# A change to a kernel

A Trainium2 kernel in raw Bass. Each change is traced through the code before it is run; then its result is given, and at the end why.

## The inputs

The reference program's inputs, by name, type and shape:

~~~text
x: float32 [6250, 64]
src: int32 [200000]
dst: int32 [200000]
edge_attr_32: float32 [200000, 32]
edge_weight: float32 [200000]
L0_gnn_pw1: float32 [64, 64]
L0_gnn_pb1: float32 [64]
L0_gnn_pw2: float32 [64, 64]
L0_gnn_pb2: float32 [64]
L0_gnn_fw1: float32 [64, 64]
L0_gnn_fb1: float32 [64]
L0_gnn_fw2: float32 [64, 64]
L0_gnn_fb2: float32 [64]
L0_gnn_cw1: float32 [128, 64]
L0_gnn_cb1: float32 [64]
L0_gnn_cw2: float32 [64, 1]
L0_gnn_cb2: float32 [1]
L0_gnn_ow1: float32 [64, 64]
L0_gnn_ob1: float32 [64]
L0_gnn_ow2: float32 [64, 64]
L0_gnn_ob2: float32 [64]
L1_gnn_W_m1: float32 [160, 80]
L1_gnn_b_m1: float32 [80]
L1_gnn_W_m2: float32 [80, 64]
L1_gnn_b_m2: float32 [64]
L1_gnn_W_c1: float32 [128, 96]
L1_gnn_b_c1: float32 [96]
L1_gnn_W_c2: float32 [96, 64]
L1_gnn_b_c2: float32 [64]
L2_gnn_W1: float32 [64, 64]
L2_gnn_b1: float32 [64]
L2_gnn_gamma1: float32 [64]
L2_gnn_beta1: float32 [64]
L2_gnn_W2: float32 [64, 64]
L2_gnn_b2: float32 [64]
L2_gnn_gamma2: float32 [64]
L2_gnn_beta2: float32 [64]
L3_gnn_W1_1: float32 [64, 64]
L3_gnn_W2_1: float32 [64, 64]
L3_gnn_W1_2: float32 [64, 64]
L3_gnn_W2_2: float32 [64, 64]
~~~

## The kernel

This version passes the check below. Parts that the changes do not touch are left out, as marked.

~~~python
from contextlib import ExitStack
import concourse.bass as bass
from concourse import mybir
F32 = mybir.dt.float32
I32 = mybir.dt.int32
BF16 = mybir.dt.bfloat16
F16 = mybir.dt.float16
ALU = mybir.AluOpType
ACT = mybir.ActivationFunctionType
AX = mybir.AxisListType.X
P = 128
N = 6250
E = 200000
D = 64
DE = 32
NT = -(-N // P)
NP = NT * P
WIN = 64
NW = NP + WIN
J = 4
GE = J * P
U = 4
NG = -(-E // (GE * U)) * U
# ... lines 24 to 27 left out
CH = 512
NCH = -(-NP // CH)
# ... lines 30 to 37 left out
class Plan:
    def __init__(self, dense, win, exact, tiles):
        self.dense, self.win, self.exact, self.tiles = dense, win, exact, tiles
        self.quarters = tiles // dense
        self.batch = 4 * dense
        self.width = NT * win
# ... lines 44 to 51 stand in the diff
    return bass.ds(start, size)
def bc(ap, shape):
    return ap.to_broadcast(shape)
class Memory:
    def __init__(self, nc, ctx):
        def sb(name, shape, dt=F32):
            return ctx.enter_context(nc.sbuf_tensor(name, shape, dt))
        self.big = sb("node_arrays", [P, 6 * NW])
        self.C, self.E, self.A, self.D, self.B, self.F = (self.big[:, k * NW:(k + 1) * NW] for k in range(6))
        self.CE, self.AD, self.DBF = self.big[:, 0:2 * NW], self.big[:, 2 * NW:4 * NW], self.big[:, 3 * NW:6 * NW]
# ... lines 62 to 64 left out
        self.dstrel = sb("target_in_window", [P, NG, J])
        self.nodeid = sb("window_node_ids", [WIN, NG])
        self.base_i = sb("window_base", [1, NG], I32)
        self.tile_i = sb("tile_window_base", [1, max(L2_PLAN.tiles, L3_PLAN.tiles)], I32)
        self.onehot = sb("onehot", [P, 2, J, WIN])
# ... lines 70 to 74 left out
        self.ident = sb("identity", [P, P])
# ... lines 76 to 84 left out
        self.ps = [ctx.enter_context(nc.psum_tensor(f"bank{k}", [P, CH], F32)) for k in range(8)]
        self.H = self.F[:, 0:NT * D].rearrange("p (t f) -> p t f", f=D)
        self.TAB = self.F[:, NW // 2:NW // 2 + NT * D].rearrange("p (t f) -> p t f", f=D)
    def carve(self, region, sizes):
        out, at = [], 0
# ... lines 90 to 102 left out
class Chain:
    def __init__(self, eng, sem):
        self.eng, self.sem, self.n = eng, sem, 0
    def __call__(self, ins):
        self.n += 1
        ins.then_inc(self.sem, 1)
        self.eng.wait_ge(self.sem, self.n)
class Stage:
    def __init__(self, nc, name):
        self.nc, self.name, self.all, self.kept = nc, name, [], []
        self.ctx = ExitStack()
    def sem(self, name):
        s = self.ctx.enter_context(self.nc.semaphore(f"{self.name}_{name}"))
        self.all.append(s)
        return s
# ... lines 118 to 121 left out
    def close(self):
        kept = sorted(s.num for s in self.kept)
        if kept:
            self.nc.gpsimd.dma_reset(range(kept[0], kept[-1] + 1))
        for s in self.all:
            self.nc.gpsimd.sem_clear(s)
        self.nc.all_engine_barrier()
        self.ctx.close()
def rows_of(table, cols):
    return table[0:NP, cols[0]:cols[1]].rearrange("(t p) f -> p t f", p=P)
def setup(nc, m, w, ins, dr):
    st = Stage(nc, "setup")
    loads, consts, idz, mins, sent, back, dve = (
        st.sem(n) for n in ("loads", "consts", "ident_zero", "mins", "sent", "back", "dve"))
    rows_in, zero_out = st.sem("rows_in"), st.sem("zero_out")
    per = NG // 98
    rows = m.A[0:98, 0:per * GE].bitcast(I32).rearrange("p (c e) -> p c e", e=GE)
# ... lines 139 to 141 left out
    T = NG * J // 98
# ... lines 143 to 147 left out
    far = m.C[0:1, 4096:4099]
# ... lines 149 to 219 left out
    def __init__(self, nc, m, st, scratch):
        self.nc, self.m, self.scratch = nc, m, scratch
        self.chain, self.var, self.std, self.h = (st.sem(n) for n in ("ln_dve", "ln_var", "ln_std", "ln_h"))
        self.turned, self.stored = st.sem("h_turned"), st.sem("hT_stored")
    def vector(self, v):
        nc, m = self.nc, self.m
        step = Chain(v, self.chain)
        mean, var, std, rstd = (m.stat[:, k, :] for k in range(4))
        scr = self.scratch[:, 0:NT * D].rearrange("p (t f) -> p t f", f=D)
        wide = [P, NT, D]
        step(nc.vector.tensor_reduce(out=mean, in_=m.x[:], axis=AX, op=ALU.add))
# ... lines 231 to 233 left out
        step(nc.vector.tensor_reduce(out=var, in_=scr, axis=AX, op=ALU.add))
# ... lines 235 to 260 left out
    step(nc.vector.scalar_tensor_tensor(out=x, in0=k, scalar=-TWO_PI_HI, in1=x, op0=ALU.mult, op1=ALU.add))
    step(nc.vector.scalar_tensor_tensor(out=x, in0=k, scalar=-TWO_PI_LO, in1=x, op0=ALU.mult, op1=ALU.add))
    return nc.vector.tensor_scalar(x, x, PI_BELOW, -PI_BELOW, ALU.min, ALU.max)
def load_windows(nc, m, sp, ins, dr, sem, n_sem):
    sp.dma_start(m.dstrel[:].bitcast(I32), ins["dst_t"].rearrange("p (g j) -> p g j", j=J)).then_inc(sem, 16)
    sp.dma_start(m.D[:, 0:NG], bc(dr["base_f"], [P, NG])).then_inc(sem, 16)
    sp.dma_start(m.base_i[:], dr["base_i"]).then_inc(sem, 16)
# ... lines 268 to 273 left out
    st = Stage(nc, name + "_win")
    landed, dve = st.sem("landed"), st.sem("dve")
    with nc.Block() as block:
        @block.sync
        def _(sp):
            load_windows(nc, m, sp, ins, dr, landed, 3)
            sp.wait_ge(landed, 48)
        @block.vector
        def _(v):
            step = Chain(v, dve)
            for z in zero:
                step(nc.vector.memset(z, 0.0))
            finish_windows(nc, m, v, step, landed)
# ... lines 287 to 289 left out
        st = Stage(nc, name)
        one_round(st)
        st.close()
        st = Stage(nc, name + "_shift")
# ... lines 294 to 306 left out
    def __init__(self, st, name):
        self.s = st.sem(name)
    def start(self, eng):
        eng.sem_inc(self.s, AHEAD)
    def done(self, eng, g, back=0):
# ... lines 312 to 316 left out
    def __init__(self, i, u, back, per=U, first=0):
        k = u - back
        self.q = i * per + k
        self.g = self.q + first if first else self.q
        self.u, self.b = k % U, k % 2
        self.turn = i * (per // U) + k // U
        self.first = first
# ... lines 324 to 327 left out
    def tiles(self, first=0, n=J):
# ... lines 329 to 340 left out
def gather_program(nc, m, pool, rows, table, idx_set, used, gathered, turns, groups=NG):
# ... lines 342 to 355 left out
def first_ids(nc, m, act, idx_set, first=0):
# ... lines 357 to 369 left out
    for k, source in enumerate(sources):
        last = nc.vector.tensor_copy(m.near[:, k, :], source[:, g.tiles(0, U * J)])
# ... lines 372 to 375 left out
    _, values = nc.values_load_multi_w_load_instructions(
        row[0:1, ds(first, n)], engines=[eng.engine], min_val=0, max_val=N,
        skip_runtime_bounds_check_because=IN_BOUNDS)
# ... lines 379 to 382 left out
    st = Stage(nc, "l0n")
    ln = Nodes(nc, m, st, m.D)
# ... lines 385 to 455 left out
        def _(sp):
            sp.wait_ge(nmd, 2 * NCH)
            sp.dma_start(rows_of(dr["tab0"], (2 * D, 3 * D)), ab3[:, :, 0:D]).then_inc(out, 16)
            sp.dma_start(rows_of(dr["tgt0"], (0, D)), ab3[:, :, D:P]).then_inc(out, 16)
            sp.wait_ge(trig, 1)
            sp.dma_start(rows_of(dr["tab0"], (0, 2 * D)), phn3).then_inc(out, 16)
            sp.wait_ge(out, 48)
    st.close()
def degree_weights(nc, m):
    st = Stage(nc, "dw")
    dve = st.sem("dve")
    rest = m.D[:, 0:NG * J]
    with nc.Block() as block:
        @block.vector
        def _(v):
            step = Chain(v, dve)
            step(nc.vector.memset(m.dw[:, :, 3:4], 1.0))
            step(nc.vector.tensor_copy(rest, m.ew[:]))
            for k in range(3):
                step(nc.vector.tensor_copy(m.dw[:, :, k], rest))
                step(nc.vector.tensor_tensor(rest, rest, m.dw[:, :, k], ALU.subtract))
    st.close()
def layer0_edges(nc, m, w, ins, dr, rounds):
    RW = 3 * D
    rows, trow, ot, win, relu, oh1 = m.carve(m.D, [(P, U * J, RW), (WIN, 2, GE), (WIN, 2, GE), (WIN, 2, D),
                                                   (P, J, D), (P, J * WIN)])
    trow = trow.bitcast(I32)
    oh1 = oh1.bitcast(BF16).rearrange("p (b j w) -> p b j w", b=2, j=J)
    degs = m.A[0:4, :]
    def one_round(st):
# ... lines 486 to 491 left out
        with nc.Block() as block:
            @block.sync
            def _(sp):
                with sp.Fori(0, TURNS) as i:
                    for u in range(U):
# ... lines 497 to 501 left out
                        sp.dma_start(win[:, b, :], dr["tgt0"][ds(base, WIN), :]).then_inc(win_in[b], 16)
            @block.gpsimd
            def _(pool):
                gather_program(nc, m, pool, rows, dr["tab0"], idx_set, seg, gathered, turns)
# ... lines 506 to 545 left out
            def _(v):
                for r in (ot_set, zs_set, ok_set, added):
                    r.start(v)
                def share(at):
# ... lines 550 to 575 left out
                    if g := at(1):
                        z_set.done(v, g.g)
                        zs_set.done(v, g.g, 1)
                        nc.vector.scalar_tensor_tensor(
                            out=relu, in0=m.ps[g.b][:, 0:J * D].rearrange("p (j f) -> p j f", f=D), scalar=0.0,
                            in1=bc(w["row_cw2"][:].unsqueeze(1), [P, J, D]), op0=ALU.max, op1=ALU.mult).then_inc(dve, 1)
                        v.wait_ge(dve, g.g + 1)
# ... lines 583 to 613 stand in the diff
            for c in range(NCH):
                lo, n = chunk(c)
                t, k = lo // P, n // P
# ... lines 617 to 622 stand in the diff
        @block.scalar
        def _(act):
            for c in range(NCH):
# ... lines 626 to 628 left out
                                     bias=w["fb2"][D:P, :]).then_inc(frd, 1)
# ... lines 630 to 635 stand in the diff
                lo, n = chunk(c)
# ... lines 637 to 655 left out
def layer1_nodes(nc, m, w, dr):
    st = Stage(nc, "l1n")
    ln = Nodes(nc, m, st, m.D)
# ... lines 659 to 662 left out
    with nc.Block() as block:
        @block.vector
        def _(v):
            ln.vector(v)
            for c, (t, k) in enumerate(cuts):
                v.wait_ge(tb, c + 1)
                nc.vector.tensor_tensor(tab[:, t:t + k, :],
                                        m.ps[2 + c % 2][:, 0:k * 2 * HM].rearrange("p (t f) -> p t f", f=2 * HM),
                                        bc(w["row_m1"][:].unsqueeze(1), [P, k, 2 * HM]), ALU.add).then_inc(tbd, 1)
        @block.scalar
        def _(act):
            ln.scalar(act)
        @block.tensor
        def _(pe):
            ln.tensor(pe)
            pe.wait_ge(ln.stored, NCH)
# ... lines 679 to 686 left out
        def _(sp):
            sp.wait_ge(tbd, len(cuts))
            sp.dma_start(rows_of(dr["tab1"], (0, HM)), tab[:, :, 0:HM]).then_inc(out, 16)
            sp.dma_start(rows_of(dr["tgt1"], (0, HM)), tab[:, :, HM:2 * HM]).then_inc(out, 16)
            sp.wait_ge(out, 32)
    st.close()
def source_digits(nc, m, step, n, hi, lo, digit):
    step(nc.vector.tensor_single_scalar(digit, m.src[:, 0:n], P.bit_length() - 1, op=ALU.arith_shift_right))
    step(nc.vector.tensor_copy(hi, digit))
    step(nc.vector.tensor_single_scalar(digit, m.src[:, 0:n], P - 1, op=ALU.bitwise_and))
    step(nc.vector.tensor_copy(lo, digit))
def layer1_edges(nc, m, w, ins, dr, rounds):
    K = WIN + DE
    rows, trow, left, right, m1, msg = m.carve(m.D, [
        (P, U * J, HM), (WIN, 2, GE), (K, 2, HM), (K, 2, GE), (HC, 2, GE), (P, 2, J, D)])
    trow = trow.bitcast(I32)
    n = NG * J
    hi, lo, digit = m.C[:, 0:n], m.C[:, n:2 * n], m.C[:, 2 * n:3 * n].bitcast(I32)
    st = Stage(nc, "l1s")
# ... lines 706 to 708 left out
        def _(v):
            step = Chain(v, dve)
            step(nc.vector.memset(m1, 1.0))
            for b in range(2):
                step(nc.vector.tensor_copy(left[WIN:K, b, :], w["w_e"][WIN:K, :]))
            source_digits(nc, m, step, n, hi, lo, digit)
    st.close()
    def one_round(st):
# ... lines 717 to 723 left out
        with nc.Block() as block:
# ... lines 725 to 736 left out
            def _(pool):
                gather_program(nc, m, pool, rows, dr["tab1"], idx_set, pre, gathered, turns)
# ... lines 739 to 792 left out
            def _(v):
                nc.vector.memset(m.hist, 0.0).then_inc(zeroed, 1)
# ... lines 795 to 819 left out
def layer1_out(nc, m, w, dr):
# ... lines 821 to 830 stand in the diff
                t, k = lo // P, n // P
                v.wait_ge(c2, c + 1)
                nc.vector.tensor_tensor(comb[:, t:t + k, :], m.ps[2 + c % 2][:, 0:k * D].rearrange("p (t f) -> p t f", f=D),
                                        bc(w["row_bc2"][:].unsqueeze(1), [P, k, D]), ALU.add).then_inc(c2d, 1)
            v.wait_ge(g, 1)
# ... lines 836 to 841 stand in the diff
                nc.scalar.activation(m.C[0:HC, lo:lo + n], m.ps[c % 2][0:HC, 0:n], ACT.Gelu,
                                     bias=w["b_c1"][:]).then_inc(c1d, 1)
            act.wait_ge(c2d, NCH)
# ... lines 845 to 862 left out
class DenseQuarter:
    def __init__(self, plan, i, u, back):
        k = u - back
        self.plan, self.k = plan, k
        self.q = i * (2 * U) + k
        self.batch = i * 2 + k // U
        self.half, self.r = (k // U) % 2, k % U
        self.i = i
    def tile(self, j):
        return self.i * (2 * U * self.plan.dense) + (self.k * self.plan.dense + j)
# ... lines 873 to 876 left out
class SumBuffers:
    def __init__(self, m, plan):
        n, cols = plan.tiles, plan.batch * plan.win
        if plan.exact:
            self.inc, self.rows, self.mark, self.row1, self.combo, self.hi, self.lo = m.carve(m.AD, [
                (P, 2, NT, cols), (P, U * J, D), (P, 2, plan.width), (P, 2, P), (P, n), (P, n), (P, n)])
            self.table = m.TAB
            self.iota = m.iota
        else:
            self.table, self.inc, self.rows, self.combo = m.carve(m.DBF, [
                (P, NT, 3 * D // 2), (P, NT, cols), (P, U * J, D), (P, n)])
            self.table = self.table.bitcast(BF16)
            self.inc = self.inc.bitcast(BF16).rearrange("p t (b c) -> p b t c", b=2)
            w2 = 2 * plan.width
            self.mark = m.marks[:, 0:w2].rearrange("p (b c) -> p b c", b=2)
            self.row1 = m.marks[:, w2:w2 + 2 * P].rearrange("p (b c) -> p b c", b=2)
            self.lo = m.ew[:, 0:n]
# ... lines 894 to 900 stand in the diff
    step(nc.vector.tensor_scalar(tmp, rel, 0.0, None, ALU.is_ge))
    step(nc.vector.scalar_tensor_tensor(out=tmp, in0=rel, scalar=float(plan.win), in1=tmp, op0=ALU.is_lt, op1=ALU.mult))
# ... lines 903 to 942 stand in the diff
    out_rows = D if plan.exact else P
    def one_round(st):
# ... lines 945 to 947 left out
        oh, seg, added, marks, made, kept, product, summed = (Ring(st, n) for n in (
# ... lines 949 to 955 left out
        with nc.Block() as block:
            @block.gpsimd
            def _(pool):
                gather_program(nc, m, pool, buf.rows, dr["tab2"], idx_set, seg, gathered, turns, plan.groups)
# ... lines 960 to 977 left out
            def _(pe):
                for r in (seg, made, product):
                    r.start(pe)
                def share(gather, tiles):
                    new, old = tiles(0), tiles(U)
                    for j in range(dense):
# ... lines 984 to 989 left out
                        if old:
                            k = old.r * dense + j
                            out = m.ps[2 + old.half]
                            cols = plan.batch * win
# ... lines 994 to 1018 left out
            def _(v):
                for r in (oh, added, marks, summed):
                    r.start(v)
                def share(gather, tiles):
# ... lines 1023 to 1030 left out
                    for j in range(dense):
                        if new:
                            n, b, k = new.tile(j), new.mod(j, 2), new.r * dense + j
                            lo, combo, weight = (m.near_tiles[:, a, k:k + 1] for a in range(3))
# ... lines 1035 to 1056 left out
                    if g := gather(0):
                        seg.done(v, g.q, 2)
                        if weighted:
                            near_columns(nc, m, v, g, oh, near, m.dstrel[:].rearrange("p g j -> p (g j)"), m.ew)
                            for j in range(J):
                                target, weight = (m.near[:, a, g.u * J + j:g.u * J + j + 1] for a in range(2))
# ... lines 1063 to 1076 left out
    def shift(step):
        n = plan.tiles
        late = m.dstrel[:, plan.first:NG, :]
        step(nc.vector.tensor_scalar(late, late, float(-WIN), None, ALU.add))
        step(nc.vector.tensor_scalar(buf.rel[:, 0:n], buf.rel[:, 0:n], float(-plan.win), None, ALU.add))
        step(nc.vector.tensor_scalar(m.base_i[:], m.base_i[:], float(WIN), float(N), ALU.add, ALU.min))
        step(nc.vector.tensor_scalar(m.tile_i[:, 0:n], m.tile_i[:, 0:n], float(plan.win), float(N), ALU.add, ALU.min))
# ... lines 1084 to 1106 stand in the diff
        def _(v):
# ... lines 1108 to 1160 stand in the diff
    mean, v_, sd, scale = (col[0:D, k:k + 1] for k in range(4))
    parts = m.F[0:D, NW // 2:NW // 2 + N // 50]
    in_parts = lambda ap: ap[:, 0:N].rearrange("p (a b) -> p a b", b=50)
    b, gamma, beta = w[f"b_g{conv}"], w[f"gamma{conv}"], w[f"beta{conv}"]
    with nc.Block() as block:
# ... lines 1166 to 1173 stand in the diff
            step(nc.vector.tensor_scalar(mean, mean, 1.0 / N, None, ALU.mult))
# ... lines 1175 to 1178 left out
            nc.vector.tensor_scalar(v_, v_, 1.0 / N, EPS, ALU.mult, ALU.add).then_inc(var, 1)
            v.wait_ge(std, 1)
# ... lines 1181 to 1185 left out
            else:
                v.sem_inc(done, 1)
                for c in range(NCH):
                    lo, n = chunk(c)
                    t, k = lo // P, n // P
                    v.wait_ge(turned, c + 1)
                    nc.vector.tensor_tensor(m.H[:, t:t + k, :], m.H[:, t:t + k, :],
                                            m.ps[c % 2][:, 0:k * D].rearrange("p (t f) -> p t f", f=D),
                                            ALU.add).then_inc(stored, 1)
                v.wait_ge(stored, NCH)
# ... lines 1196 to 1198 left out
        def _(act):
            act.wait_ge(var, 1)
            nc.scalar.activation(sd, v_, ACT.Sqrt).then_inc(std, 1)
        @block.tensor
        def _(pe):
            if conv == 1:
                pe.wait_ge(done, 1)
# ... lines 1206 to 1325 stand in the diff
def store_x(m, sp, out_dram, out):
    full = N // P
    sp.dma_start(out_dram[0:full * P, :].rearrange("(t p) f -> p t f", p=P), m.x[:, 0:full, :]).then_inc(out, 16)
    sp.dma_start(out_dram[full * P:N, :], m.x[0:N - full * P, full, :]).then_inc(out, 16)
    sp.wait_ge(out, 32)
def gnn_kernel(nc, a, out, stop=None):
    with ExitStack() as ctx:
        m = Memory(nc, ctx)
        m.gathered = [ctx.enter_context(nc.semaphore(f"gathered{u}")) for u in range(U)]
        m.rounds = ctx.enter_context(nc.sbuf_tensor("rounds", [1, 3], I32))
        m.hist = ctx.enter_context(nc.sbuf_tensor("source_counts", [WIN, P], F32))[:]
        m.dw = m.F[:, 0:2 * NG * J].bitcast(BF16).rearrange("p (t k) -> p t k", k=4)
        w, loads = {}, []
        def weight(name, shape, *parts):
            t = ctx.enter_context(nc.sbuf_tensor("w_" + name, shape, F32))
            w[name] = t
            for where, what in parts:
                loads.append((t[where], what))
# ... lines 1344 to 1348 left out
        al, top, bot = s(None), s(0, D), s(D, P)
        left, right = (al, s(0, D)), (al, s(D, P))
# ... lines 1351 to 1372 left out
        weight("w_c1b", [D, HC], ((al, al), a["L1_gnn_W_c1"][D:2 * D, :]))
# ... lines 1374 to 1393 stand in the diff
        with nc.Block() as block:
            @block.vector
            def _(v):
                step = Chain(v, dve)
                step(nc.vector.memset(w["row_ab"][:], 0.0))
                step(nc.vector.memset(w["row_m1"][:], 0.0))
                step(nc.vector.memset(w["w_m2"][:], 0.0))
        st.close()
        rounds, rounds2, rounds3 = setup(nc, m, w, ins, dr)
        st = Stage(nc, "turns")
# ... lines 1404 to 1406 left out
            def _(v):
                step = Chain(v, dve)
                step(nc.vector.tensor_scalar(w["b_ph"][0:D, :], w["b_ph"][0:D, :], PI / 2, None, ALU.add))
                step(nc.vector.tensor_scalar(w["b_ph"][D:P, :], w["b_ph"][D:P, :], PI, None, ALU.add))
                step(nc.vector.tensor_scalar(w["row_ph"][:, D:P], w["row_ph"][:, D:P], PI / 2, None, ALU.add))
# ... lines 1412 to 1419 left out
                def _(sp):
                    store_x(m, sp, out, o)
            st.close()
            return True
        layer0_nodes(nc, m, w, dr)
# ... lines 1425 to 1432 stand in the diff
        first_windows(nc, m, ins, dr, "l1", [m.E])
        layer1_edges(nc, m, w, ins, dr, rounds)
        layer1_out(nc, m, w, dr)
# ... lines 1436 to 1452 stand in the diff
    import concourse.bacc as bacc
# ... lines 1454 to 1456 left out
    tiles = lambda v: np.ascontiguousarray(v.reshape(NG * J, P).T)
# ... lines 1458 to 1460 left out
    ea = np.pad(a.pop("edge_attr_32"), ((0, pad), (0, 0)))
# ... lines 1462 to 1469 stand in the diff
    for name, v in a.items():
# ... lines 1471 to 1476 left out
~~~

## The check

Each version is built for the chip and then run in the instruction-level simulator with its race detector on. The run must end, and the outputs must be finite and agree with the reference within bounds. A version can fail by a data race, a semaphore race, a deadlock, NaN or inf, wrong values, a read of memory that it has not written, or a refusal by the build. The simulator fills memory that was never written with NaN and refuses most reads of bytes that still belong to an earlier tile. The race detector takes semaphore waits and drains, with what follows from them, as order. Queue order serves between TensorE's matmuls and transposes, except in the row-tile case below; on another engine it does not order a compute instruction's write after an earlier compute instruction's read, whatever the distance. It also counts as data races, when nothing orders them, two engines on one PSUM bank and 32-partition quadrant, reads included; two matmuls from different row tiles of one tiling mode into one bank and quadrant; and two Pool instructions in which different Q7 cores both read or both write the same 16 partitions, the cores being counted from each operand's start partition. A wait on an engine's compute instruction covers its earlier compute instructions. Most reads of SBUF or PSUM bytes last written under another tensor's name are refused, padding included.

## Change 1, to the kernel above

~~~diff
--- before.py
+++ after.py
@@ -44,8 +44,8 @@
         self.first = tiles // J
         self.groups = -(-E // GE) - self.first
         assert tiles % self.batch == 0 and tiles % J == 0 and self.width <= CH
-L2_PLAN = Plan(dense=3, win=7, exact=True, tiles=672)
-L3_PLAN = Plan(dense=6, win=10, exact=False, tiles=936)
+L2_PLAN = Plan(dense=3, win=6, exact=True, tiles=672)
+L3_PLAN = Plan(dense=6, win=8, exact=False, tiles=936)
 def chunk(c):
     return c * CH, min(CH, NP - c * CH)
 def ds(start, size):
@@ -583,31 +583,51 @@
                         zs_set.inc(nc.vector.tensor_reduce(out=m.zsum[:, g.b, :], in_=relu, axis=AX, op=ALU.add))
                 slots(v, share)
     edge_rounds(nc, m, rounds, "l0e", one_round)
-def spread_degrees(nc, m, w):
-    st = Stage(nc, "deg")
-    pr, prd = st.sem("product"), st.sem("product_read")
-    with nc.Block() as block:
-        @block.tensor
-        def _(pe):
-            for c in range(NCH):
-                lo, n = chunk(c)
-                if c >= 2:
-                    pe.wait_ge(prd, c - 1)
-                nc.tensor.matmul(m.ps[c % 2][:, 0:n], w["spread"][:], m.A[0:4, lo:lo + n],
-                                 start=True, stop=True).then_inc(pr, 1)
-        @block.scalar
-        def _(act):
-            for c in range(NCH):
-                lo, n = chunk(c)
-                act.wait_ge(pr, c + 1)
-                nc.scalar.copy(m.B[:, lo:lo + n], m.ps[c % 2][:, 0:n]).then_inc(prd, 1)
-    st.close()
-def layer0_out(nc, m, w):
+class Roots:
+    def __init__(self, nc, m, st, dr, parts):
+        self.nc, self.m, self.dr, self.parts = nc, m, dr, parts
+        self.moved, self.chain, self.degree, self.root, self.inverse = (
+            st.sem("deg_" + n) for n in ("moved", "dve", "degree", "root", "inverse"))
+        self.d = m.onehot[0:NT].rearrange("t b j w -> t (b j w)").rearrange("t (k p) -> t k p", k=4)
+        self.values = self.d[:, 2:4, :] if parts else m.hist[0:NT, :]
+        self.rows = self.dr["roots"][0:2, :] if parts else self.dr["roots"][2:3, :]
+    def sync_in(self, sp):
+        sp.dma_start(self.dr["degs"], self.m.A[0:4, 0:NP]).then_inc(self.moved, 16)
+        sp.wait_ge(self.moved, 16)
+        sp.dma_start(self.d, self.dr["degs"].rearrange("k (t p) -> t k p", p=P)).then_inc(self.moved, 16)
+    def vector(self, v):
+        nc, step = self.nc, Chain(v, self.chain)
+        if self.parts:
+            v.wait_ge(self.moved, 32)
+            d = self.d
+            step(nc.vector.tensor_tensor(d[:, 0, :], d[:, 0, :], d[:, 1, :], ALU.add))
+            step(nc.vector.tensor_tensor(d[:, 2, :], d[:, 0, :], d[:, 2, :], ALU.add))
+            step(nc.vector.tensor_scalar(d[:, 2, :], d[:, 2, :], 1.0, None, ALU.add))
+            nc.vector.tensor_scalar(d[:, 3, :], d[:, 3, :], 1.0, None, ALU.max).then_inc(self.degree, 1)
+        else:
+            nc.vector.tensor_scalar(self.values, self.values, 1.0, None, ALU.max).then_inc(self.degree, 1)
+        v.wait_ge(self.root, 1)
+        nc.vector.reciprocal(self.values, self.values).then_inc(self.inverse, 1)
+    def scalar(self, act):
+        act.wait_ge(self.degree, 1)
+        self.nc.scalar.activation(self.values, self.values, ACT.Sqrt).then_inc(self.root, 1)
+    def sync_out(self, sp):
+        sp.wait_ge(self.inverse, 1)
+        so_far = 32 if self.parts else 0
+        to = self.rows.rearrange("k (t p) -> t k p", p=P)
+        sp.dma_start(to, self.values if self.parts else self.values.unsqueeze(1)).then_inc(self.moved, 16)
+        sp.wait_ge(self.moved, so_far + 16)
+def layer0_out(nc, m, w, dr):
     st = Stage(nc, "l0o")
     mul, fr, frd, o1, o1d, o2, o2d, dve = (
         st.sem(n) for n in ("mul", "freq", "freq_read", "o1", "o1_read", "o2", "o2_read", "dve"))
     O1 = m.D
+    roots = Roots(nc, m, st, dr, parts=True)
     with nc.Block() as block:
+        @block.sync
+        def _(sp):
+            roots.sync_in(sp)
+            roots.sync_out(sp)
         @block.vector
         def _(v):
             nc.vector.tensor_tensor(m.E[:, 0:NP], m.E[:, 0:NP], m.C[:, 0:NP], ALU.mult).then_inc(mul, 1)
@@ -617,6 +637,8 @@
                 v.wait_ge(o2, c + 1)
                 nc.vector.tensor_tensor(m.H[:, t:t + k, :], m.ps[4 + c % 2][:, 0:k * D].rearrange("p (t f) -> p t f", f=D),
                                         bc(w["row_ob2"][:].unsqueeze(1), [P, k, D]), ALU.add).then_inc(o2d, 1)
+                if c == NCH // 2:
+                    roots.vector(v)
             v.wait_ge(o2d, NCH)
             nc.vector.tensor_tensor(m.x[:], m.x[:], m.H, ALU.add).then_inc(dve, 1)
             v.wait_ge(dve, 1)
@@ -630,6 +652,8 @@
                 act.wait_ge(o1, c + 1)
                 nc.scalar.activation(O1[0:D, lo:lo + n], m.ps[2 + c % 2][0:D, 0:n], ACT.Relu,
                                      bias=w["ob1"][:]).then_inc(o1d, 1)
+                if c == NCH // 2 + 1:
+                    roots.scalar(act)
         @block.tensor
         def _(pe):
             for c in range(NCH):
@@ -821,10 +845,17 @@
     st = Stage(nc, "l1o")
     c1, c1d, c2, c2d, g, dve = (st.sem(n) for n in ("c1", "c1_read", "c2", "c2_read", "gelu", "dve"))
     comb = m.D[:, 0:NT * D].rearrange("p (t f) -> p t f", f=D)
+    roots, ahead = Roots(nc, m, st, dr, parts=False), st.sem("ahead")
     with nc.Block() as block:
+        @block.sync
+        def _(sp):
+            sp.dma_start(m.B[0:D, 0:NP], bc(dr["roots"][0:1, :], [D, NP])).then_inc(ahead, 16)
+            roots.sync_out(sp)
+            sp.wait_ge(ahead, 16)
         @block.vector
         def _(v):
             step = Chain(v, dve)
+            roots.vector(v)
             step(nc.vector.tensor_tensor(m.x[:], m.x[:], m.H, ALU.add))
             for c in range(NCH):
                 lo, n = chunk(c)
@@ -836,6 +867,7 @@
             step(nc.vector.tensor_tensor(m.x[:], m.x[:], comb, ALU.add))
         @block.scalar
         def _(act):
+            roots.scalar(act)
             for c in range(NCH):
                 lo, n = chunk(c)
                 act.wait_ge(c1, c + 1)
@@ -894,7 +926,8 @@
             self.hi = m.ew[:, n:n + n // 2].bitcast(F16)
             self.iota = m.iota16
         self.scratch = self.combo
-        self.tmp = m.E[:, 2048:2048 + n]
+        self.far = m.A if plan.exact else m.E
+        self.tmp = self.far[:, 2048:2048 + n]
         self.rel = m.dstrel[:].rearrange("p g j -> p (g j)")
 def tile_combinations(nc, m, plan, buf, step, tmp):
     rel = buf.rel[:, 0:plan.tiles]
@@ -903,40 +936,29 @@
     step(nc.vector.scalar_tensor_tensor(out=buf.combo, in0=rel, scalar=1.0, in1=buf.hi, op0=ALU.add, op1=ALU.add))
     step(nc.vector.tensor_tensor(buf.combo, buf.combo, tmp, ALU.mult))
     step(nc.vector.tensor_scalar(buf.combo, buf.combo, -1.0, None, ALU.add))
-def sum_windows(nc, m, ins, dr, name, plan):
-    st = Stage(nc, name + "_win")
-    landed, dve = st.sem("landed"), st.sem("dve")
-    buf, n = SumBuffers(m, plan), plan.tiles
-    group_base, tile_base = m.E[:, 0:NG], m.E[:, 1024:1024 + n]
-    with nc.Block() as block:
-        @block.sync
-        def _(sp):
-            sp.dma_start(m.dstrel[:].bitcast(I32), ins["dst_t"].rearrange("p (g j) -> p g j", j=J)).then_inc(landed, 16)
-            sp.dma_start(group_base, bc(dr["base_f"], [P, NG])).then_inc(landed, 16)
-            sp.dma_start(m.base_i[:], dr["base_i"]).then_inc(landed, 16)
-            sp.dma_start(tile_base, bc(dr["tbase_f"][:, 0:n], [P, n])).then_inc(landed, 16)
-            sp.dma_start(m.tile_i[:, 0:n], dr["tbase_i"][:, 0:n]).then_inc(landed, 16)
-            sp.wait_ge(landed, 80)
-        @block.vector
-        def _(v):
-            step = Chain(v, dve)
-            if not plan.exact:
-                for k in range(3):
-                    part = buf.table[:, :, k * D:(k + 1) * D]
-                    step(nc.vector.tensor_copy(part, m.TAB))
-                    if k < 2:
-                        step(nc.vector.tensor_tensor(m.TAB, m.TAB, part, ALU.subtract))
-            source_digits(nc, m, step, n, buf.hi, buf.lo, buf.scratch.bitcast(I32))
-            step(nc.vector.tensor_scalar(buf.hi, buf.hi, float(plan.win), None, ALU.mult))
-            v.wait_ge(landed, 80)
-            step(nc.vector.tensor_copy(m.dstrel[:], m.dstrel[:].bitcast(I32)))
-            late = m.dstrel[:, plan.first:NG, :]
-            step(nc.vector.tensor_tensor(late, late, bc(group_base[:, plan.first:NG].unsqueeze(2),
-                                                        [P, NG - plan.first, J]), ALU.subtract))
-            step(nc.vector.tensor_tensor(buf.rel[:, 0:n], buf.rel[:, 0:n], tile_base, ALU.subtract))
-            tile_combinations(nc, m, plan, buf, step, buf.tmp)
-            step(nc.vector.memset(m.E, 0.0))
-    st.close()
+class SumWindows:
+    def __init__(self, nc, m, st, ins, dr, plan):
+        self.nc, self.m, self.ins, self.dr, self.plan = nc, m, ins, dr, plan
+        self.landed = st.sem("windows_landed")
+        self.buf = SumBuffers(m, plan)
+        self.group_base, self.tile_base = self.buf.far[:, 0:NG], self.buf.far[:, 1024:1024 + plan.tiles]
+    def sync(self, sp):
+        m, dr, n = self.m, self.dr, self.plan.tiles
+        for to, what in ((m.dstrel[:].bitcast(I32), self.ins["dst_t"].rearrange("p (g j) -> p g j", j=J)),
+                         (self.group_base, bc(dr["base_f"], [P, NG])), (m.base_i[:], dr["base_i"]),
+                         (self.tile_base, bc(dr["tbase_f"][:, 0:n], [P, n])), (m.tile_i[:, 0:n], dr["tbase_i"][:, 0:n])):
+            sp.dma_start(to, what).then_inc(self.landed, 16)
+    def vector(self, v, step):
+        nc, m, buf, plan, n = self.nc, self.m, self.buf, self.plan, self.plan.tiles
+        source_digits(nc, m, step, n, buf.hi, buf.lo, buf.scratch.bitcast(I32))
+        step(nc.vector.tensor_scalar(buf.hi, buf.hi, float(plan.win), None, ALU.mult))
+        v.wait_ge(self.landed, 80)
+        step(nc.vector.tensor_copy(m.dstrel[:], m.dstrel[:].bitcast(I32)))
+        late = m.dstrel[:, plan.first:NG, :]
+        step(nc.vector.tensor_tensor(late, late, bc(self.group_base[:, plan.first:NG].unsqueeze(2),
+                                                    [P, NG - plan.first, J]), ALU.subtract))
+        step(nc.vector.tensor_tensor(buf.rel[:, 0:n], buf.rel[:, 0:n], self.tile_base, ALU.subtract))
+        tile_combinations(nc, m, plan, buf, step, buf.tmp)
 def sum_sources(nc, m, dr, rounds, name, plan):
     buf = SumBuffers(m, plan)
     weighted, win, dense, width = plan.exact, plan.win, plan.dense, plan.width
@@ -1084,23 +1106,28 @@
         rows = buf.rows.rearrange("p a b -> p (a b)")
         tile_combinations(nc, m, plan, buf, step, rows[:, 0:n])
     edge_rounds(nc, m, rounds, name, one_round, shift)
-def turn_to_nodes(nc, m, pe, src_region, bank0, turned, stored):
+def turn_chunk(nc, m, pe, source, bank0, c, ready, turned, stored):
+    lo, n = chunk(c)
+    if ready:
+        pe.wait_ge(ready, c + 1)
+    if c >= 2:
+        pe.wait_ge(stored, c - 1)
+    for j in range(n // P):
+        last = nc.tensor.transpose(m.ps[bank0 + c % 2][:, j * D:(j + 1) * D],
+                                   source[0:D, lo + j * P:lo + (j + 1) * P], m.ident[0:D, 0:D])
+    last.then_inc(turned, 1)
+def turn_to_nodes(nc, m, pe, source, bank0, turned, stored):
     for c in range(NCH):
-        lo, n = chunk(c)
-        if c >= 2:
-            pe.wait_ge(stored, c - 1)
-        for j in range(n // P):
-            last = nc.tensor.transpose(m.ps[bank0 + c % 2][:, j * D:(j + 1) * D],
-                                       src_region[0:D, lo + j * P:lo + (j + 1) * P], m.ident[0:D, 0:D])
-        last.then_inc(turned, 1)
-def layer2_in(nc, m, w, dr, conv):
+        turn_chunk(nc, m, pe, source, bank0, c, None, turned, stored)
+def layer2_in(nc, m, w, ins, dr, conv):
     st = Stage(nc, f"l2n{conv}")
     first = conv == 0
     ln = Nodes(nc, m, st, m.D) if first else None
-    dve, rt, dg, us, zt, ztd, zn, znd, out = (
-        st.sem(n) for n in ("dve", "root", "deg", "u_set", "zt", "zt_read", "zn", "zn_read", "out"))
-    dinv, deg = m.B[0:D, 0:NP], m.B[0:D, 0:NP]
-    U_, Z = m.D[0:D, 0:NP], m.C[0:D, 0:NP]
+    windows = SumWindows(nc, m, st, ins, dr, L2_PLAN)
+    dve, us, zt, ztd, zn, znd, out = (
+        st.sem(n) for n in ("dve", "u_set", "zt", "zt_read", "zn", "zn_read", "out"))
+    dinv = m.B[0:D, 0:NP]
+    U_ = m.C[0:D, 0:NP]
     W_ = w[f"w_g{conv}"]
     with nc.Block() as block:
         @block.vector
@@ -1108,53 +1135,50 @@
             step = Chain(v, dve)
             if first:
                 ln.vector(v)
-                nc.vector.tensor_scalar(deg, deg, 1.0, None, ALU.add).then_inc(dg, 1)
-                v.wait_ge(rt, 1)
-                step(nc.vector.reciprocal(dinv, dinv))
                 v.wait_ge(ln.stored, NCH)
             nc.vector.tensor_tensor(U_, m.A[0:D, 0:NP], dinv, ALU.mult).then_inc(us, 1)
-            for c in range(NCH):
-                lo, n = chunk(c)
-                t, k = lo // P, n // P
-                v.wait_ge(zn, c + 1)
-                nc.vector.tensor_copy(m.TAB[:, t:t + k, :], m.ps[4 + c % 2][:, 0:k * D].rearrange(
-                    "p (t f) -> p t f", f=D)).then_inc(znd, 1)
+            v.wait_ge(us, 1)
+            step(nc.vector.memset(m.E[0:D, NP:NW], 0.0))
+            windows.vector(v, step)
         @block.scalar
         def _(act):
             if first:
                 ln.scalar(act)
-                act.wait_ge(dg, 1)
-                nc.scalar.activation(dinv, deg, ACT.Sqrt).then_inc(rt, 1)
             for c in range(NCH):
                 lo, n = chunk(c)
+                t, k = lo // P, n // P
                 act.wait_ge(zt, c + 1)
-                nc.scalar.copy(Z[:, lo:lo + n], m.ps[2 + c % 2][0:D, 0:n]).then_inc(ztd, 1)
+                nc.scalar.copy(m.E[0:D, lo:lo + n], m.ps[2 + c % 2][0:D, 0:n]).then_inc(ztd, 1)
+                act.wait_ge(zn, c + 1)
+                nc.scalar.copy(m.TAB[:, t:t + k, :], m.ps[4 + c % 2][:, 0:k * D].rearrange(
+                    "p (t f) -> p t f", f=D)).then_inc(znd, 1)
         @block.tensor
         def _(pe):
-            if first:
-                ln.tensor(pe)
-            pe.wait_ge(us, 1)
-            for c in range(NCH):
+            def product(c):
                 lo, n = chunk(c)
                 if c >= 2:
                     pe.wait_ge(ztd, c - 1)
                 nc.tensor.matmul(m.ps[2 + c % 2][0:D, 0:n], W_[:], U_[:, lo:lo + n], start=True, stop=True).then_inc(zt, 1)
-                if c >= 2:
-                    pe.wait_ge(znd, c - 1)
-                for j in range(n // P):
-                    last = nc.tensor.matmul(m.ps[4 + c % 2][:, j * D:(j + 1) * D], U_[:, lo + j * P:lo + (j + 1) * P],
-                                            W_[:], start=True, stop=True)
-                last.then_inc(zn, 1)
+            if first:
+                ln.tensor(pe)
+            pe.wait_ge(us, 1)
+            product(0)
+            for c in range(NCH):
+                if c + 1 < NCH:
+                    product(c + 1)
+                turn_chunk(nc, m, pe, m.E, 4, c, ztd, zn, znd)
         @block.sync
         def _(sp):
+            sp.wait_ge(us, 1)
+            windows.sync(sp)
             sp.wait_ge(znd, NCH)
             sp.dma_start(rows_of(dr["tab2"], (0, D)), m.TAB).then_inc(out, 16)
             sp.wait_ge(out, 16)
     st.close()
 def layer2_out(nc, m, w, dr, conv):
     st = Stage(nc, f"l2o{conv}")
-    dve, var, std, done, turned, stored, out = (
-        st.sem(n) for n in ("dve", "var", "std", "done", "turned", "stored", "out"))
+    dve, scaled, var, std, done, turned, stored, ahead = (
+        st.sem(n) for n in ("dve", "scaled", "var", "std", "done", "turned", "stored", "ahead"))
     col = m.col
     Eo = m.E[0:D, 0:NP]
     sq = m.D[0:D, 0:NP]
@@ -1166,8 +1190,8 @@
         @block.vector
         def _(v):
             step = Chain(v, dve)
-            step(nc.vector.tensor_tensor(Eo, Eo, m.C[0:D, 0:NP], ALU.add))
-            step(nc.vector.tensor_tensor(Eo, Eo, m.B[0:D, 0:NP], ALU.mult))
+            nc.vector.tensor_tensor(Eo, Eo, m.B[0:D, 0:NP], ALU.mult).then_inc(scaled, 1)
+            v.wait_ge(scaled, 1)
             step(nc.vector.tensor_scalar(Eo, Eo, b[:], None, ALU.add))
             step(nc.vector.tensor_reduce(out=parts, in_=in_parts(Eo), axis=AX, op=ALU.add))
             step(nc.vector.tensor_reduce(out=mean, in_=parts, axis=AX, op=ALU.add))
@@ -1206,120 +1230,130 @@
                 turn_to_nodes(nc, m, pe, m.A, 0, turned, stored)
         @block.sync
         def _(sp):
-            if conv == 0:
-                sp.dma_start(dr["degout"].rearrange("a (t p) -> (a t) p", p=P), m.hist[0:NT, :]).then_inc(out, 16)
-                sp.wait_ge(out, 16)
+            if conv == 1:
+                sp.dma_start(m.C[:, 0:NP], bc(dr["roots"][1:2, :], [P, NP])).then_inc(ahead, 16)
+                sp.wait_ge(scaled, 1)
+                sp.dma_start(m.B[0:D, 0:NP], bc(dr["roots"][2:3, :], [D, NP])).then_inc(ahead, 16)
+                sp.wait_ge(ahead, 32)
     st.close()
-def layer3_in(nc, m, w, dr, conv):
+def layer3_in(nc, m, w, ins, dr, conv):
     st = Stage(nc, f"l3n{conv}")
     first = conv == 0
     ln = Nodes(nc, m, st, m.D) if first else None
-    dve, rt, dg, us, turned, stored, out, degs = (
-        st.sem(n) for n in ("dve", "root", "deg", "u_set", "turned", "stored", "out", "degs_in"))
-    U_ = m.D[0:D, 0:NP]
-    both = (m.B[0:D, 0:NP], m.C[0:D, 0:NP])[:2 if first else 1]
+    windows = SumWindows(nc, m, st, ins, dr, L3_PLAN)
+    dve, us, turned, stored, out = (st.sem(n) for n in ("dve", "u_set", "turned", "stored", "out"))
+    U_, table, rest = m.B[0:D, 0:NP], m.H, m.B[:, 0:NT * D].rearrange("p (t f) -> p t f", f=D)
     with nc.Block() as block:
         @block.vector
         def _(v):
             step = Chain(v, dve)
             if first:
                 ln.vector(v)
-            v.wait_ge(degs, 16 * len(both))
-            for r in both:
-                nc.vector.tensor_scalar(r, r, 1.0, None, ALU.max).then_inc(dg, 1)
-            v.wait_ge(rt, len(both))
-            for r in both:
-                step(nc.vector.reciprocal(r, r))
-            if first:
                 v.wait_ge(ln.stored, NCH)
-            nc.vector.tensor_tensor(U_, m.A[0:D, 0:NP], m.B[0:D, 0:NP], ALU.mult).then_inc(us, 1)
-            for c in range(NCH):
-                lo, n = chunk(c)
-                t, k = lo // P, n // P
-                v.wait_ge(turned, c + 1)
-                nc.vector.tensor_copy(m.TAB[:, t:t + k, :], m.ps[4 + c % 2][:, 0:k * D].rearrange(
-                    "p (t f) -> p t f", f=D)).then_inc(stored, 1)
+            nc.vector.tensor_tensor(U_, m.A[0:D, 0:NP], U_, ALU.mult).then_inc(us, 1)
+            windows.vector(v, step)
+            step(nc.vector.memset(m.E, 0.0))
+            v.wait_ge(stored, NCH)
+            left = table
+            for k in range(3):
+                part = windows.buf.table[:, :, k * D:(k + 1) * D]
+                step(nc.vector.tensor_copy(part, left))
+                if k < 2:
+                    step(nc.vector.tensor_tensor(rest, left, part, ALU.subtract))
+                    left = rest
         @block.scalar
         def _(act):
             if first:
                 ln.scalar(act)
-            act.wait_ge(dg, len(both))
-            for r in both:
-                nc.scalar.activation(r, r, ACT.Sqrt).then_inc(rt, 1)
+            for c in range(NCH):
+                lo, n = chunk(c)
+                t, k = lo // P, n // P
+                act.wait_ge(turned, c + 1)
+                nc.scalar.copy(table[:, t:t + k, :], m.ps[4 + c % 2][:, 0:k * D].rearrange(
+                    "p (t f) -> p t f", f=D)).then_inc(stored, 1)
         @block.tensor
         def _(pe):
             if first:
                 ln.tensor(pe)
             pe.wait_ge(us, 1)
-            turn_to_nodes(nc, m, pe, m.D, 4, turned, stored)
+            turn_to_nodes(nc, m, pe, m.B, 4, turned, stored)
         @block.sync
         def _(sp):
+            windows.sync(sp)
             if first:
-                sp.dma_start(m.C[0:D, 0:NP], m.B[D:P, 0:NP]).then_inc(degs, 16)
-            sp.dma_start(m.B[0:D, 0:NP], bc(dr["degout"], [D, NP])).then_inc(degs, 16)
+                sp.wait_ge(ln.stored, NCH)
+                sp.dma_start(m.A[D:P, 0:NP], m.A[0:D, 0:NP]).then_inc(out, 16)
             sp.wait_ge(stored, NCH)
-            sp.dma_start(rows_of(dr["tab2"], (0, D)), m.TAB).then_inc(out, 16)
-            sp.wait_ge(out, 16)
+            sp.dma_start(rows_of(dr["tab2"], (0, D)), table).then_inc(out, 16)
+            sp.wait_ge(out, 32 if first else 16)
     st.close()
-def layer3_out(nc, m, w, conv, out_dram):
+def layer3_out(nc, m, w, dr, conv, out_dram):
     st = Stage(nc, f"l3o{conv}")
-    dve, ready, pr, prd, out, fold, folded = (
-        st.sem(n) for n in ("dve", "ready", "product", "product_read", "out", "fold", "folded"))
-    A, Eo, M = m.A[0:D, 0:NP], m.E[0:D, 0:NP], m.D[0:D, 0:NP]
-    w1, w2 = w[f"w_n1{conv}"], w[f"w_n2{conv}"]
-    full = N // P
+    ready, pr, prd, out, fold, folded, ahead = (
+        st.sem(n) for n in ("ready", "product", "product_read", "out", "fold", "folded", "ahead"))
+    both = m.D
+    w12 = w[f"w_n{conv}"]
     with nc.Block() as block:
         @block.vector
         def _(v):
-            step = Chain(v, dve)
-            for c in range(NCH):
+            def left_and_right(c):
                 lo, n = chunk(c)
+                at = slice(lo, lo + n)
                 v.wait_ge(fold, c + 1)
-                nc.vector.tensor_tensor(Eo[:, lo:lo + n], m.ps[4 + c % 2][0:D, 0:n], m.C[0:D, lo:lo + n],
-                                        ALU.mult).then_inc(folded, 1)
-            v.wait_ge(folded, NCH)
-            step(nc.vector.tensor_tensor(M, Eo, A, ALU.mult))
-            nc.vector.tensor_tensor(Eo, Eo, A, ALU.add).then_inc(ready, 1)
-            if conv == 1:
-                for c in range(NCH):
-                    lo, n = chunk(c)
-                    t, k = lo // P, n // P
-                    v.wait_ge(pr, c + 1)
-                    nc.vector.tensor_tensor(m.x[:, t:t + k, :], m.x[:, t:t + k, :],
-                                            m.ps[c % 2][:, 0:k * D].rearrange("p (t f) -> p t f", f=D),
-                                            ALU.add).then_inc(prd, 1)
+                nc.vector.tensor_tensor(m.E[:, at], m.ps[4 + c % 2][:, 0:n], m.C[:, at], ALU.mult).then_inc(folded, 1)
+                v.wait_ge(folded, c + 1)
+                nc.vector.tensor_tensor(both[0:D, at], m.E[0:D, at], m.A[0:D, at], ALU.add)
+                nc.vector.tensor_tensor(both[D:P, at], m.E[D:P, at], m.A[D:P, at], ALU.mult).then_inc(ready, 1)
+            def add_to_x(c):
+                lo, n = chunk(c)
+                t, k = lo // P, n // P
+                v.wait_ge(pr, c + 1)
+                nc.vector.tensor_tensor(m.x[:, t:t + k, :], m.x[:, t:t + k, :],
+                                        m.ps[c % 2][:, 0:k * D].rearrange("p (t f) -> p t f", f=D),
+                                        ALU.add).then_inc(prd, 1)
+            left_and_right(0)
+            for c in range(1, NCH + 1):
+                if c < NCH:
+                    left_and_right(c)
+                if conv == 1:
+                    add_to_x(c - 1)
         @block.scalar
         def _(act):
             if conv == 0:
                 for c in range(NCH):
                     lo, n = chunk(c)
                     act.wait_ge(pr, c + 1)
-                    nc.scalar.activation(m.A[0:D, lo:lo + n], m.ps[c % 2][0:D, 0:n], ACT.Relu).then_inc(prd, 1)
+                    nc.scalar.activation(m.A[:, lo:lo + n], m.ps[c % 2][:, 0:n], ACT.Relu).then_inc(prd, 1)
         @block.tensor
         def _(pe):
-            for c in range(NCH):
+            def add_halves(c):
                 lo, n = chunk(c)
                 if c >= 2:
                     pe.wait_ge(folded, c - 1)
-                nc.tensor.matmul(m.ps[4 + c % 2][0:D, 0:n], w["fold"][:], m.E[:, lo:lo + n],
+                nc.tensor.matmul(m.ps[4 + c % 2][:, 0:n], w["fold"][:], m.E[:, lo:lo + n],
                                  start=True, stop=True).then_inc(fold, 1)
-            pe.wait_ge(ready, 1)
+            add_halves(0)
+            add_halves(1)
             for c in range(NCH):
                 lo, n = chunk(c)
+                pe.wait_ge(ready, c + 1)
                 if c >= 2:
                     pe.wait_ge(prd, c - 1)
                 if conv == 0:
-                    nc.tensor.matmul(m.ps[c % 2][0:D, 0:n], w1[:], Eo[:, lo:lo + n], start=True, stop=False)
-                    last = nc.tensor.matmul(m.ps[c % 2][0:D, 0:n], w2[:], M[:, lo:lo + n], start=False, stop=True)
+                    last = nc.tensor.matmul(m.ps[c % 2][:, 0:n], w12[:], both[:, lo:lo + n], start=True, stop=True)
                 else:
                     for j in range(n // P):
-                        at, to = slice(lo + j * P, lo + (j + 1) * P), m.ps[c % 2][:, j * D:(j + 1) * D]
-                        nc.tensor.matmul(to, Eo[:, at], w1[:], start=True, stop=False)
-                        last = nc.tensor.matmul(to, M[:, at], w2[:], start=False, stop=True)
+                        last = nc.tensor.matmul(m.ps[c % 2][:, j * D:(j + 1) * D], both[:, lo + j * P:lo + (j + 1) * P],
+                                                w12[:, 0:D], start=True, stop=True)
                 last.then_inc(pr, 1)
+                if c + 2 < NCH:
+                    add_halves(c + 2)
         @block.sync
         def _(sp):
-            if conv == 1:
+            if conv == 0:
+                sp.dma_start(m.B[0:D, 0:NP], bc(dr["roots"][2:3, :], [D, NP])).then_inc(ahead, 16)
+                sp.wait_ge(ahead, 16)
+            else:
                 sp.wait_ge(prd, NCH)
                 store_x(m, sp, out_dram, out)
     st.close()
@@ -1374,20 +1408,19 @@
         weight("b_c1", [HC, 1], ((al, al), col(a["L1_gnn_b_c1"])))
         weight("w_c2", [HC, D], ((al, al), a["L1_gnn_W_c2"]))
         weight("row_bc2", [P, D], ((al, al), row(a["L1_gnn_b_c2"], P)))
-        weight("spread", [4, P], ((al, al), a["spread"]))
-        weight("fold", [P, D], ((al, al), a["fold"]))
+        weight("fold", [P, P], ((al, al), a["fold"]))
         for k in range(2):
             weight(f"w_g{k}", [D, D], ((al, al), a[f"L2_gnn_W{k + 1}"]))
             weight(f"b_g{k}", [D, 1], ((al, al), col(a[f"L2_gnn_b{k + 1}"])))
             weight(f"gamma{k}", [D, 1], ((al, al), col(a[f"L2_gnn_gamma{k + 1}"])))
             weight(f"beta{k}", [D, 1], ((al, al), col(a[f"L2_gnn_beta{k + 1}"])))
-            weight(f"w_n1{k}", [D, D], ((al, al), a[f"L3_gnn_W1_{k + 1}"]))
-            weight(f"w_n2{k}", [D, D], ((al, al), a[f"L3_gnn_W2_{k + 1}"]))
+            weight(f"w_n{k}", [P, P], *(((half, cols), a[f"L3_gnn_W{h}_{k + 1}"])
+                                        for h, half in ((1, top), (2, bot)) for cols in (s(0, D), s(D, P))))
         dr = {name: nc.dram_tensor(name, shape, dt, kind="Internal").ap() for name, shape, dt in (
             ("tab0", [NP, 3 * D], F32), ("tgt0", [NW, D], F32), ("tab1", [NP, HM], F32), ("tgt1", [NW, HM], F32),
             ("tab2", [NP, D], F32), ("base_f", [1, NG], F32), ("base_i", [1, NG], I32), ("reach", [1, NG], F32),
             ("tbase_f", [1, NG * J], F32), ("tbase_i", [1, NG * J], I32), ("treach", [1, NG * J], F32),
-            ("degout", [1, NP], F32))}
+            ("degs", [4, NP], F32), ("roots", [3, NP], F32))}
         ins = dict(a, loads=loads)
         st = Stage(nc, "zero")
         dve = st.sem("dve")
@@ -1425,8 +1458,7 @@
         first_windows(nc, m, ins, dr, "l0", [m.E, m.A[0:4, :]])
         degree_weights(nc, m)
         layer0_edges(nc, m, w, ins, dr, rounds)
-        layer0_out(nc, m, w)
-        spread_degrees(nc, m, w)
+        layer0_out(nc, m, w, dr)
         if stopped(0):
             return
         layer1_nodes(nc, m, w, dr)
@@ -1436,17 +1468,15 @@
         if stopped(1):
             return
         for conv in range(2):
-            layer2_in(nc, m, w, dr, conv)
-            sum_windows(nc, m, ins, dr, f"l2{conv}", L2_PLAN)
+            layer2_in(nc, m, w, ins, dr, conv)
             sum_sources(nc, m, dr, rounds2, f"l2e{conv}", L2_PLAN)
             layer2_out(nc, m, w, dr, conv)
         if stopped(2):
             return
         for conv in range(2):
-            layer3_in(nc, m, w, dr, conv)
-            sum_windows(nc, m, ins, dr, f"l3{conv}", L3_PLAN)
+            layer3_in(nc, m, w, ins, dr, conv)
             sum_sources(nc, m, dr, rounds3, f"l3e{conv}", L3_PLAN)
-            layer3_out(nc, m, w, conv, out)
+            layer3_out(nc, m, w, dr, conv, out)
 STOP = None
 def kernel(**inputs):
     import numpy as np
@@ -1462,8 +1492,7 @@
     a["x"] = np.pad(a["x"], ((0, NP - N), (0, 0)))
     a["src_t"], a["dst_t"], a["ew_t"] = tiles(src), tiles(dst), tiles(ew)
     a["dst_rows"] = np.ascontiguousarray(dst.reshape(NG, GE))
-    a["spread"] = np.repeat(np.array([[1, 0], [1, 0], [1, 0], [0, 1]], np.float32), D, axis=1)
-    a["fold"] = np.tile(np.eye(D, dtype=np.float32), (2, 1))
+    a["fold"] = np.tile(np.eye(D, dtype=np.float32), (2, 2))
     a["ea_T"] = np.ascontiguousarray(ea.T)
     nc = bacc.Bacc("TRN2", target_bir_lowering=False, num_devices=1)
     arrays, aps = {}, {}
~~~

### Trace

1. The hunks, in order.
- Plans: `win` 7→6 (L2) and 10→8 (L3), which changes `width` and `SumBuffers` offsets.
- `Roots` replaces `spread_degrees`. It touches `m.onehot`, `m.hist`, `degs`, `roots` and the `deg_*` semaphores.
- `layer0_out`: sync work, plus roots calls at chunks 6 and 7.
- `layer1_out`: roots of `hist`, and a prefetch into `B[0:D]`.
- `SumBuffers.far`: A for L2, E for L3.
- `SumWindows` runs inside the node stages.
- `layer2_in`: U in C, product into E, transposes from E to TAB through banks 4 and 5.
- `layer2_out`: no add of C; prefetches into C and B.
- `layer3_in`: U in B, table in `m.H`, remainder in B, A duplicated into the upper half.
- `layer3_out`: 128-row fold and product, chunk by chunk.
- Weights, DRAM tensors, `fold` [P, P]; calls rewired.

2. Constants: NT = 49, NP = 6272, NW = 6336, NG = 98·4 = 392, NCH = 13, last chunk 128 columns. Widths are 49·6 = 294 and 49·8 = 392, both ≤ 512. Batches are 12 and 24; 672 = 56·12 and 936 = 39·24, so the assertion holds.

3. `Roots`, parts. `m.onehot` has 2·4·64 = 512 columns = 4·128, so `d` is [49, 4, 128]. SP moves `A[0:4, 0:NP]` out and waits for 16 before the reload. Vector waits for 32. Rows 0, 1 and 2 are summed through `step`, row 3 is clamped, then `degree` is incremented; `A wait on an engine's compute instruction covers its earlier compute instructions`. Scalar roots both rows, and Vector inverts after `root`. The store raises `moved` to 48, which is awaited. All writes stay under the onehot name.

4. Can chunk 6 of `layer0_out` deadlock? Vector has already incremented `o2d` to 7 and `degree` to 1 before it waits for `root`. Scalar reaches `roots.scalar(act)` after chunk 7's `o1`. The PE's chunk 7 needs at most earlier chunks' reads by Vector, by the visible double-buffer pattern, but the PE lines are left out. Nothing printed closes a cycle.

5. `layer1_out`. `hist[0:NT]` is clamped, rooted and inverted, then stored; `so_far` = 0, so the wait is for 16. The other DMA writes `B[0:D]` on its own semaphore `ahead`, awaited at 16. Row 0 of `roots` was completed in `layer0_out`. No conflict is printed.

6. `layer2_in`. The AD carve is: inc 2·49·72 = 7056, rows to 8080, mark to 8668, row1 to 8924, combo to 9596, hi to 10268, lo to 10940, within 12672. Combo, hi and lo therefore lie in D. The bases and `tmp` lie in A up to 2720. SP waits for `us` before writing A, and U has then finished reading A. Vector rewrites D only after `ln.stored` and `us`. Scalar writes `E[0:D, 0:NP]` and Vector clears `E[0:D, NP:NW]`, which is disjoint.

7. The PE loop of that stage. The order is product 0, product 1, turn 0 (`ztd` ≥ 1), product 2 (`ztd` ≥ 1), turn 1 (`ztd` ≥ 2). Scalar alternates copy Z(c) and copy table(c); its wait for `zn` = 1 needs only turn 0, which product 1 does not block. At c = 6, product 7 waits for `ztd` ≥ 6, turn 6 for `ztd` ≥ 7 and `znd` ≥ 5. At c = 12 no product remains. Each bank is refilled only after its reader. No cycle.

8. `layer2_out`. The B prefetch waits for `scaled`, the last B read printed. C is no longer read there after U was used. Both land by `ahead` = 32.

9. `layer3_in`: where do the `SumWindows` buffers lie? The non-exact carve of `m.DBF` starts at `at` = 0:
- table 49·96 = 4704, at 0..4704
- inc 49·(24·8) = 9408, at 4704..14112
- rows 16·64 = 1024, at 14112..15136
- combo 936, at 15136..16072
`DBF` is D, B, F, so F begins at 2·6336 = 12672. Combo is therefore F columns 2464..3400. The body of `carve` is left out, but the sizes and the start at zero are printed. With the old `win=10`, inc was 11760 and combo began at F column 4816.

10. The new `table` is `m.H` = `F[:, 0:3136]`. It overlaps combo in F columns 2464..3136, or 672 columns on all partitions. In table tiles this is t = 38 (second half) to 48, i.e. Scalar chunks 9 (tiles 36..39) to 12.

11. Is anything ordering the two? Vector does `nc.vector.tensor_tensor(U_, m.A[0:D, 0:NP], U_, ALU.mult).then_inc(us, 1)` and goes straight into `windows.vector(v, step)`. There `source_digits` writes `buf.scratch.bitcast(I32)`, which is combo, and `tile_combinations` writes and rereads combo. Its only outside wait is `v.wait_ge(self.landed, 80)`, for DMAs. `v.wait_ge(stored, NCH)` comes after all of it.

12. The Scalar side. It waits for `turned`, which PE increments after `us` and then transposes of B. `us` is incremented before the windows work begins, so it covers none of the combo writes. Neither `turned` nor `stored` waits on the windows chain; for its transposes of B PE waits only for `us` and `stored`. So Scalar's `nc.scalar.copy(table[:, t:t + k, :], ...)` for c = 9..12 is unordered with Vector's writes and reads of combo. The Trainium skill's overview says engines are independent processors and unsynced access to one memory is a real hazard. The detector sees a write-write pair on SBUF with no path between. It is certain on any schedule, as no wait joins them.

13. Ordering aside, the bytes cannot serve both: combo must survive to `sum_sources`, while the upper table tiles must survive until `tensor_copy(part, left)`. So wrong values would follow too, but later than the race. The store of `table` to `tab2` likewise reads those bytes, ordered after `stored` only.

14. Remaining places. `rest` in `B[:, 0:3136]` is written after `stored` = 13, when PE has read B; the part destination D columns 0..4704 does not meet it. In `layer3_out` the upper-half operands all start at partition 64, one quadrant. `ready` rides on the second operation and covers the first. `add_halves(c + 2)` waits for `folded` ≥ c + 1, already implied by `ready`. `both[D:P]` is multiplied and `w12` stacks W1 over W2, so the product matches. No other fault is found.

15. Forecast: the stages before L3 show no fault in their printed lines. In `layer3_in`, conv 0, the shrunken `inc` pulls combo down into `m.H`, and Scalar's table copies race with Vector's window arithmetic. This data race is met before any output could be compared.

Verdict before the run: it fails with a data race (chance of passing: 4 in 100).

### Result

The version failed with a data race.

~~~text
RaceCondition: Single-core race (core 0)
WRITE(node_arrays) without proper synchronization with prior op READ(node_arrays) which is DVE instruction #13490, but this WRITE is only synchronized with DVE instructions through #13486.
Prior Instruction I-10877 : DVE TensorCopy wait:S[l3n0_dve]>=3 out=[dt.float32@edge_weights_set:[[1568, 128], [1, 936]]] in=[dt.int32@node_arrays_set+34144:[[38016, 128], [1, 936]]]  update:S[l3n0_dve]++1
Current Instruction I-10960 : ACT TensorCopy wait:S[l3n0_turned]>=10 out=[dt.float32@node_arrays_set+33984:[[38016, 128], [1, 256]]] in=[dt.float32@bank5_set:[[512, 128], [1, 256]]]  update:S[l3n0_stored]++1
~~~

## Trying a fix

Steps 9 to 12 found it. The prior DVE read I-10877 covers 936 columns at offset 34144 = 5·6336 + 2464, `combo` in F. The ACT write I-10960, for `turned` 10 (c = 9), starts at 33984, F column 2304, and overlaps from 2464. `combo` needs bytes outside `m.H`, as step 13 requires.

~~~diff
--- before.py
+++ after.py
@@ -916,6 +916,7 @@
             self.iota = m.iota
         else:
-            self.table, self.inc, self.rows, self.combo = m.carve(m.DBF, [
-                (P, NT, 3 * D // 2), (P, NT, cols), (P, U * J, D), (P, n)])
+            self.table, self.inc, self.rows = m.carve(m.DBF, [
+                (P, NT, 3 * D // 2), (P, NT, cols), (P, U * J, D)])
+            self.combo = m.F[:, NW // 2:NW // 2 + n]
             self.table = self.table.bitcast(BF16)
             self.inc = self.inc.bitcast(BF16).rearrange("p t (b c) -> p b t c", b=2)
~~~

`combo` moves to F columns 3168..4104, past `m.H`, which ends at 3136, and inside 6336. `rows` ends at 2464, `rest` lies in B and the table parts in D, so nothing printed in this stage meets it. The old carve covered these columns too during `sum_sources`. Later L3 code, never reached before, and the left-out parts of `Nodes` and the narrower windows remain the risk; the printed waits of `layer3_out` appear complete. Chance of passing: 85 in 100.

The patched version passed the check.

By the offsets, `combo` at F columns 3168..4104 is clear of `m.H`, and the run met no race and no wrong value with it there. Earlier stages do write those columns, as `m.TAB` in `layer2_in` and as `parts` in `layer2_out`, but each ends in `st.close()` before `layer3_in` starts. It does not show a chip's result, as the patched version was not run on one. The patch cures the fault: the shared bytes are gone and no wait is added. It gives up no part of the change and no overlap of work. The printed lines show no other place to mend.

## Why change 1 failed

The rule is the check's: only waits or drains, with what follows from them, order two engines on SBUF. In the passing kernel `combo` overlapped `m.TAB` too, but `sum_windows` was a later stage and split the table before it wrote `combo`. The skill's overview calls unsynced access to one memory a real hazard, and table and digits overwrite each other, so a chip is harmed (not run).

The trace in hindsight. The forecast of the trace was right. Steps 9 to 12 decided it, and the carve sum, the 672 columns and chunks 9 to 12 hold when recounted.

Step 12 says "The detector sees a write-write pair", but the message names a Vector read of `combo` followed by Scalar's write. Write-write overlaps exist as well, but are not the pair reported.

Step 9 assumed the body of `carve`, which is left out; the offset +34144 confirms it. Step 4 left the PE order in `layer0_out` open; that the run reached `l3n0`, and that the patched version passed, settles it for the simulator. Step 13's wrong values were not observed; the patched version has no such overlap.

To carry over. When a change resizes carved buffers, or moves work from separate stages into one block, recompute the carved offsets and compare them with each region that another engine or a DMA reads or writes in that block. Where two regions overlap and one side writes, look for a wait between them, and check that neither content is still needed when the other overwrites it.
